# Macaron transformer layer: gated expert feed-forward, multi-head attention, gated expert feed-forward

A Trainium2 kernel in raw Bass, and a series of changes to it. Each change is traced through the code, then its result is given.

The kernel normalises 2048 tokens and runs eight gated experts, adds the result to `xt`, runs 16-head attention, and repeats the expert stage. Most operands are split into high and low parts, so the PE forms a product from several matmuls. In attention, each quad of heads is 32 steps: the PE writes scores into a ring of three two-bank PSUM slots, the DVE takes the maximum, ACT the exponential, and Pool the low part, and the PE accumulates values in banks 6 and 7. The DVE copies finished heads to `oT`, `outproj` multiplies them by `wo_sb`, and the DVE adds the result into `aT`. Counting semaphores with preset credits (`EXP0`, `LO0`, `AV0`, `O0`, `OP0`, `SUM0`) order most reuses of a bank or slot in attention.

## The inputs

The reference program's inputs, by name, type and shape:

~~~text
L0_attn_x: float32 [2, 1024, 128]
L0_attn_query_proj: float32 [16, 16, 128]
L0_attn_key_proj: float32 [16, 16, 128]
L0_attn_value_proj: float32 [16, 64, 128]
L0_attn_output_proj: float32 [128, 16, 64]
L0_ffn_Wr: float32 [128, 8]
L0_ffn_br: float32 [8]
L0_ffn_W1: float32 [8, 128, 512]
L0_ffn_b1: float32 [8, 512]
L0_ffn_W2: float32 [8, 512, 128]
L0_ffn_b2: float32 [8, 128]
~~~

## The kernel

This version passes the check below. Parts that the changes do not touch are left out, as marked.

~~~python
import concourse.bass as bass
from concourse import mybir
from contextlib import ExitStack
F32 = mybir.dt.float32
F32R = mybir.dt.float32r
ALU = mybir.AluOpType
ACT = mybir.ActivationFunctionType
AX = mybir.AxisListType
P = 128
D = 128
B, N = 2, 1024
TOK = B * N
NT = TOK // P
GR = TOK // 512
TPG = NT // GR
E, M = 8, 512
MC = M // P
H, KD, VD = 16, 16, 64
QUAD = 4
QUADS = H // QUAD
MT = N // P
LN_EPS = 1e-5
EPS = 1e-9
SCALE = float(KD) ** -0.5
PARTS = 4
C_ID, C_PRI = 0, P
C_W = P + E
def macaron_kernel(nc, x, cst, wqk, wv, wo, wr, br, w1, b1, w2, b2, out):
    ctx = ExitStack()
    with ctx:
        def sem(name):
            return ctx.enter_context(nc.semaphore(name))
        def sb(name, shape, dt, stack=ctx):
            return stack.enter_context(nc.sbuf_tensor(name, shape, dt))
        ps = ctx.enter_context(nc.psum_tensor("ps", [P, 8 * 512], F32))
        def bank(b, n=1):
            return ps[:, b * 512:(b + n) * 512]
# ... lines 38 to 79 left out
        RING = 4
        att = ExitStack()
        V = sb("V", [P, NT, H * VD], F32, att)
# ... lines 83 to 107 left out
        qkd = nc.dram_tensor("qk_parts", [2, H, 2, KD, TOK], F32, kind="Internal").ap()
        gd = [nc.dram_tensor(f"gates{f}", [P, P], F32, kind="Internal").ap() for f in range(2)]
# ... lines 110 to 130 left out
        def back_bank(n, g):
            return g % 2 if n.k == 2 else (4, 5, 0, 1)[g]
        def back_pe(pe, n, g):
            if n.k == 2 and g >= 2:
                pe.wait_ge(n.res, g - 1)
            for t in range(TPG):
                at = (g * TPG + t) * P
                last = nc.tensor.transpose(bank(back_bank(n, g))[:, t * P:(t + 1) * P], n.src[:, at:at + P], ident)
            last.then_inc(n.back, 1)
        def residual_dve(dve, n, g):
            dve.wait_ge(n.back, g + 1)
            xg = xt[:, g * TPG:(g + 1) * TPG, :]
            nc.vector.tensor_tensor(xg, xg, bank(back_bank(n, g)).rearrange("p (t d) -> p t d", d=D),
                                    ALU.add).then_inc(n.res, 1)
        def forward_pe(pe, n, g):
            pe.wait_ge(n.xn, g + 1)
            if g >= 2:
                pe.wait_ge(n.lo, g - 1)
            for t in range(TPG):
                last = nc.tensor.transpose(bank(6 + g % 2)[:, t * P:(t + 1) * P], xn[:, g % 2, t, :], ident)
            last.then_inc(n.fwd, 1)
        def norm_pe(pe, n, F):
            for g in range(GR + 1):
                if n.k == 2 and g < 2:
                    pe.wait_ge(s_sum, B * QUADS * OUTS + SUM0 - 1 + g)
                    back_pe(pe, n, g + 2)
                if g < GR:
# ... lines 158 to 166 left out
        def norm_act(act, n):
            for g in range(GR):
                high_act(act, n, g)
        def norm_pool(pool, n):
            for g in range(GR):
                r = rstd[:, g * TPG:(g + 1) * TPG]
                pool.wait_ge(n.mv, g + 1)
                nc.gpsimd.tensor_scalar(r, mv[:, g * TPG:(g + 1) * TPG, 1], LN_EPS, None, ALU.add).then_inc(n.eps, 1)
                pool.wait_ge(n.eps, g + 1)
                nc.gpsimd.tensor_tensor(r, r, mhalf[:, :], ALU.pow).then_inc(n.rstd, 1)
        def statistics_dve(dve, n, g):
            if n.src is None:
                dve.wait_ge(s_x[g], 16)
            else:
                residual_dve(dve, n, g)
                dve.wait_ge(n.res, g + 1)
            for t in range(g * TPG, (g + 1) * TPG):
                last = nc.vector.bn_stats(stats[:, t, :], xt[:, t, :])
            last.then_inc(n.st, 1)
            dve.wait_ge(n.st, g + 1)
            for t in range(g * TPG, (g + 1) * TPG):
                last = nc.vector.bn_aggr(mv[:, t, :], stats[:, t, :])
            last.then_inc(n.mv, 1)
        def scaled_dve(dve, n, g):
            dve.wait_ge(n.rstd, g + 1)
            if g >= 2:
                dve.wait_ge(n.fwd, g - 1)
            for t in range(TPG):
                a = g * TPG + t
                last = nc.vector.tensor_scalar(xn[:, g % 2, t, :], xt[:, a, :], mv[:, a, 0:1], rstd[:, a:a + 1],
                                               ALU.subtract, ALU.mult)
            last.then_inc(n.xn, 1)
        def low_dve(dve, n, g):
            cols = slice(g * 512, (g + 1) * 512)
            dve.wait_ge(n.hi, g + 1)
            nc.vector.tensor_tensor(xlo[:, cols], bank(6 + g % 2), xhi[:, cols].bitcast(F32),
                                    ALU.subtract).then_inc(n.lo, 1)
        def norm_dve(dve, n):
            done = 2 if n.k == 2 else 0
            for g in range(done, GR + 2):
                if g < GR:
                    statistics_dve(dve, n, g)
                if done <= g - 1 < GR:
                    scaled_dve(dve, n, g - 1)
                if g >= 2:
                    low_dve(dve, n, g - 2)
        class Ffn:
            def __init__(self, f, n, after):
                self.f, self.n, self.after = f, n, after
                self.logit = sem(f"f{f}_logit")
# ... lines 217 to 240 left out
        SKEW = 3
        def load_expert(q, F, e, u):
            q.dma_start(w1raw[:, u, :], w1[bass.ds(e, 1), :, :].rearrange("a p n -> (a p) n")).then_inc(F.w[u], 16)
            q.dma_start(w2raw[:, u, :], w2[bass.ds(e, 1), :, :].rearrange("a p n -> (a p) n")).then_inc(F.w[u], 16)
        def load_gates(q, F, e, u):
            src = gd[F.f].rearrange("a b -> (a b)").rearrange("(e n) -> e n", e=E)[bass.ds(e, 1), :]
            q.dma_start(gb[:, u, :], src.broadcast_to([P, TOK])).then_inc(F.gb[u], 16)
        def load_bias(q, F, e, u):
            q.dma_start(b1_sb[:, u, :], b1[bass.ds(e, 1), :, :].rearrange("a p n -> (a p) n")).then_inc(F.b1[u], 16)
        def first_weights_sync(sp, F):
            for e in range(2):
                load_expert(sp, F, e, e)
                load_bias(sp, F, e, e)
        def first_weights_act(act, F):
            act.wait_ge(F.w[0], 32)
            high_weights(F, 0)
        def first_weights_pool(pool, F):
            pool.wait_ge(F.whi, 1)
            low_weights(F, 0)
        def high_weights(F, u):
            nc.scalar.activation(w1hi[:, u, :], w1raw[:, u, :], ACT.Copy)
            nc.scalar.activation(w2hi[:, u, :], w2raw[:, u, :], ACT.Copy).then_inc(F.whi, 1)
        def low_weights(F, u):
            nc.gpsimd.tensor_tensor(w1lo[:, u, :], w1raw[:, u, :], w1hi[:, u, :].bitcast(F32), ALU.subtract)
            nc.gpsimd.tensor_tensor(w2lo[:, u, :], w2raw[:, u, :], w2hi[:, u, :].bitcast(F32),
                                    ALU.subtract).then_inc(F.wready, 1)
        def ffn_sync(sp, F):
# ... lines 268 to 272 left out
            with sp.Fori(0, E // 2 - 1) as i:
# ... lines 274 to 276 left out
                for u in range(2):
                    sp.wait_ge(F.gelu, i * 32 + 16 * (u + 1))
                    load_bias(sp, F, i * 2 + (u + 2), u)
                    sp.wait_ge(F.scaled, i * 8 + (S0 + 4 * (u + 1)))
                    load_gates(sp, F, i * 2 + (u + 2), u)
        def ffn_units(eng, body):
            body(0, True, False)
            with eng.Fori(1, E // 2 - 1) as i:
                body(i, False, False)
            body(E // 2 - 1, False, True)
        def completed(s):
            return {2 * GR - 2: (0, 1), 2 * GR - 1: (2, 3)}.get(s, ())
        def next_expert(i, s):
            return s % GR == 0 and not (isinstance(i, int) and i == E // 2 - 1 and s >= GR)
        def logits_pe(pe, F, g):
            pe.wait_ge(F.n.x32, g + 1)
            for t in range(g * TPG, (g + 1) * TPG):
                last = nc.tensor.matmul(bank(5)[:, t * E:(t + 1) * E], xf[:, t * P:(t + 1) * P], wr_sb[:, :],
                                        start=True, stop=True)
            last.then_inc(F.logit, 1)
        def ffn_pe(pe, F):
            pe.wait_ge(F.n.lo, GR)
            def hidden(i, s, mc):
                u, tt = (s // GR) % 2, s % GR
                if tt == 0 and mc == 0:
                    pe.wait_ge(F.wready, i * 2 + (s // GR + 1))
                if not (isinstance(i, int) and i == 0 and s == 0):
                    pe.wait_ge(F.gelu, i * 32 + (4 * s + mc - 3))
                w = slice(mc * P, (mc + 1) * P)
                cols = slice(tt * 512, (tt + 1) * 512)
# ... lines 307 to 309 left out
            def output(i, s, mc):
                u, tt = s // GR, s % GR
                if mc == 0:
                    pe.wait_ge(F.scaled, i * 8 + (s + S0 - 3))
                pe.wait_ge(F.lo, i * 32 + (4 * s + mc + 1 + L0))
                w = slice(mc * D, (mc + 1) * D)
                y = bank(4 + s % 4)
                nc.tensor.matmul(y, w2lo[:, u, w], hhi[:, s % 2, mc, :], start=(mc == 0), stop=False)
                nc.tensor.matmul(y, w2hi[:, u, w], hlo[:, s % 2, mc, :], start=False, stop=False)
                last = nc.tensor.matmul(y, w2hi[:, u, w], hhi[:, s % 2, mc, :], start=False, stop=(mc == MC - 1))
                if mc == MC - 1:
                    last.then_inc(F.y, 1)
            for mc in range(MC):
                hidden(0, 0, mc)
            def body(i, first, last):
                for s in range(2 * GR):
                    if first and s == 2:
                        pe.wait_ge(F.g, 1)
                        nc.tensor.transpose(bank(7)[:, 0:P], gte[:, :, :].rearrange("p e t -> p (e t)"),
                                            ident).then_inc(F.gT, 1)
                    for mc in range(MC):
                        if not (last and s == 2 * GR - 1):
                            hidden(i, s + 1, mc)
                        if first and s == 3 and mc == 0:
                            pe.wait_ge(F.gTs, 1)
                        output(i, s, mc)
                    for g in completed(s) if last else ():
                        pe.wait_ge(F.acc, A0 + GR * (E - 1) + g + 1)
                        if g == 2:
                            pe.wait_ge(F.gelu, GR * E * MC)
                        back_pe(pe, F.after, g)
            ffn_units(pe, body)
        def ffn_act(act, F):
            act.wait_ge(F.sh, 1)
            nc.scalar.activation(pr[:, :, :], pr[:, :, :], ACT.Exp).then_inc(F.ex, 1)
            def front(i, s):
                u = s // GR % 2
                if s % GR == 0:
                    act.wait_ge(F.b1[u], i * 16 + (s // (2 * GR) + 1) * 16)
                for mc in range(MC):
                    act.wait_ge(F.h, i * 32 + (4 * s + mc + 1))
                    act.wait_ge(F.lo, i * 32 + (4 * s + mc + 1))
                    nc.scalar.activation(hf[:, mc, :], bank(mc), ACT.Gelu,
                                         bias=b1_sb[:, u, mc:mc + 1]).then_inc(F.gelu, 1)
            def back(i, s):
                if next_expert(i, s):
                    u = (s // GR + 1) % 2
                    e = i * 2 + s // GR
                    act.wait_ge(F.y, e * 4 + Y0)
                    act.wait_ge(F.w[u], (i + (s // GR + 1) // 2) * 32 + 32)
                    high_weights(F, u)
            def body(i, first, last):
                for s in range(2 * GR):
                    if not (last and s == 2 * GR - 1):
                        front(i, s + 1)
                    back(i, s)
            front(0, 0)
            ffn_units(act, body)
        def ffn_pool(pool, F):
            nc.gpsimd.memset(acc[:, :], 0.0).then_inc(F.acc0, 1)
            if F.f == 0:
                first_weights_pool(pool, F)
                att_weights_pool(pool)
            def body(i, first, last):
                for s in range(2 * GR):
                    tt = s % GR
                    pool.wait_ge(F.scaled, i * 8 + (s + 1 + S0))
                    a = acc[:, tt * 512:(tt + 1) * 512]
                    nc.gpsimd.tensor_tensor(a, a, ysc[:, s % 2, :], ALU.add).then_inc(F.acc, 1)
                    if tt == GR - 2 and not last:
                        pool.wait_ge(F.whi, i * 2 + (s // GR + 3))
                        low_weights(F, s // GR)
# ... lines 382 to 385 left out
        def ffn_dve(dve, F):
# ... lines 387 to 394 left out
            nc.vector.memset(mark[:, 0 + 4 * F.f:1 + 4 * F.f], 0.0).then_inc(F.scaled, S0)
            nc.vector.memset(mark[:, 1 + 4 * F.f:2 + 4 * F.f], 0.0).then_inc(F.acc, A0)
            nc.vector.memset(mark[:, 2 + 4 * F.f:3 + 4 * F.f], 0.0).then_inc(F.y, Y0)
            nc.vector.memset(mark[:, 3 + 4 * F.f:4 + 4 * F.f], 0.0).then_inc(F.lo, L0)
            def router():
                count = [0]
                def link(ins):
                    count[0] += 1
                    ins.then_inc(F.chain, 1)
                def linked():
                    dve.wait_ge(F.chain, count[0])
                def over(t):
                    return t.unsqueeze(2).broadcast_to([P, NT, E])
# ... lines 408 to 460 left out
            def front(i, s, gates=iter(())):
                dve.wait_ge(F.y, i * 8 + (s + Y0 - 1))
                for mc in range(MC):
                    dve.wait_ge(F.gelu, i * 32 + (4 * s + mc + 1))
                    nc.vector.tensor_copy(hhi[:, s % 2, mc, :], hf[:, mc, :]).then_inc(F.hi, 1)
                    next(gates, None)
                    dve.wait_ge(F.hi, i * 32 + (4 * s + mc + 1))
                    nc.vector.tensor_tensor(hlo[:, s % 2, mc, :], hf[:, mc, :], hhi[:, s % 2, mc, :].bitcast(F32),
                                            ALU.subtract).then_inc(F.lo, 1)
                    next(gates, None)
            def back(i, s):
                u, tt = s // GR, s % GR
                if tt == 0:
                    dve.wait_ge(F.gb[u], i * 16 + 16)
                dve.wait_ge(F.y, i * 8 + (s + 1 + Y0))
                dve.wait_ge(F.acc, i * 8 + (s + A0 - 1))
                nc.vector.scalar_tensor_tensor(ysc[:, s % 2, :], bank(4 + s % 4), b2_sb[:, bass.ds(i * 2 + u, 1)],
                                               gb[:, u, tt * 512:(tt + 1) * 512], ALU.add,
                                               ALU.mult).then_inc(F.scaled, 1)
            def body(i, first, last):
                for s in range(2 * GR):
                    if not (last and s + SKEW >= 2 * GR):
                        front(i, s + SKEW)
                    back(i, s)
                    for g in completed(s) if last else ():
                        if F.f == 1:
                            residual_dve(dve, F.after, g)
                        elif g < 2:
                            statistics_dve(dve, F.after, g)
            gates = router()
            for _ in range(3):
                next(gates)
            for s in range(SKEW):
                front(0, s, gates)
            for _ in gates:
                pass
            dve.wait_ge(F.gT, 1)
            nc.vector.tensor_copy(gT[:, :], bank(7)[:, 0:P]).then_inc(F.gTs, 1)
# ... lines 499 to 519 left out
        s_rs = sem("s_rs")
        s_vsh = sem("s_vsh")
        s_vsl = sem("s_vsl")
        s_vsn = sem("s_vsn")
        s_av = sem("s_av")
        s_avh = sem("s_avh")
        s_o = sem("s_o")
        s_op = sem("s_op")
        s_sum = sem("s_sum")
        EXP0, LO0, AV0, O0, OP0, SUM0 = 3, RING, 8, 2, 4, 3
        STEPS = 4 * MT
        PST = 2 * MT
        CYCLE = 4
        WHOLE = [1]
        SPLIT = [r for r in range(CYCLE) if r not in WHOLE]
        def step(i, b, s):
            return i * STEPS + (b * QUADS * STEPS + s)
        def kind(s):
            return WHOLE if s % CYCLE in WHOLE else SPLIT
        def is_whole(s):
            return kind(s) is WHOLE
        def nth(i, b, s):
            n, per_quad = len(kind(s)), STEPS // CYCLE * len(kind(s))
            return i * per_quad + (b * QUADS * per_quad + s // CYCLE * n + kind(s).index(s % CYCLE))
        def slot_of(s):
            return nth(0, 0, s) % (2 if is_whole(s) else RING)
        def wait_slot(eng, i, b, s):
            used = s - 1
            while kind(used) is not kind(s) or slot_of(used) != slot_of(s):
                used -= 1
            eng.wait_ge(s_av, step(i, b, used + (AV0 + 1)))
        LEAD = 6
        OUTS = STEPS // MT
        def ring_slot(s):
            r = s % STEPS
            return (r + sum(x < r for x in range(LEAD % MT, STEPS, MT))) % 3
        OUT_SLOT = (LEAD % MT + 1) % 3
        def out_bank(i, b, s):
            very_last = isinstance(i, int) and b == B - 1 and s == STEPS + MT - 1
            return 2 * (ring_slot(STEPS - 1) if very_last else OUT_SLOT)
        def out_number(i, b, s):
            return i * OUTS + (b * QUADS * OUTS + (s + 1) // MT - 2)
        ROTATED = range(MT, STEPS + MT)
        def quads(eng, b, body):
            with eng.Fori(0, QUADS - 1) as i:
                body(i, b)
            body(QUADS - 1, b)
        def placed(i, b, s):
            if s >= STEPS and isinstance(i, int) and i == QUADS - 1:
                i, b, s = 0, b + 1, s - STEPS
            return (i, b, s) if b < B else None
        def head(i, b, h):
            return i * 4 + (b * H + h)
        UNITS = [(what, hg, g) for g in range(GR) for what in range(2) for hg in range(2)]
        def att_sync(sp):
            def load_pair(b, j, u):
                cols = slice(b * N, (b + 1) * N)
                for hh in range(2):
                    for part in range(2):
                        rows = slice(hh * 64 + 2 * part * KD, hh * 64 + 2 * (part + 1) * KD)
                        src = qkd[0, bass.ds(j * 2 + hh, 1), part, :, cols].broadcast_to([2, KD, N])
                        sp.dma_start(qs[rows, u, :].bitcast(F32), src).then_inc(s_pair[u], 16)
                    rows = slice(hh * 64, hh * 64 + PARTS * KD)
                    src = qkd[1, bass.ds(j * 2 + hh, 1), :, :, cols].rearrange("a c k n -> (a c k) n")
                    src = src.unsqueeze(0).broadcast_to([2, 2 * KD, N])
                    sp.dma_start(ks[rows, u, hh, :].bitcast(F32), src).then_inc(s_pair[u], 16)
            def load_wo(j, u):
                for part in range(2):
                    sp.dma_start(wo_sb[part * VD:(part + 1) * VD, 2 * u:2 * u + 2, :],
                                 wo[bass.ds(j * 2, 2), :, :].rearrange("a v d -> v a d")).then_inc(s_wo[u], 16)
            def load_values(b, j, u):
                src = V[:, b * MT:(b + 1) * MT, bass.ds(j * (2 * VD), 2 * VD)]
                sp.dma_start(vq[:, u, :, :], src).then_inc(s_vq[u], 16)
# ... lines 593 to 608 left out
            load_pair(0, 1, 1)
            sp.wait_ge(s_va, NT)
            for p in range(2):
                load_values(0, p, p)
# ... lines 613 to 616 left out
            def body(i, b):
                wrapped = isinstance(i, int)
                if wrapped and b == B - 1:
                    return
                for u in range(2):
                    sp.wait_ge(s_s, step(i, b, (u + 1) * PST))
                    if wrapped:
                        load_pair(b + 1, u, u)
                    else:
                        load_pair(b, i * 2 + (u + 2), u)
                    sp.wait_ge(s_av, step(i, b, (u + 1) * PST + AV0))
                    if wrapped:
                        load_values(b + 1, u, u)
                    else:
                        load_values(b, i * 2 + (u + 2), u)
                for u in range(2):
                    sp.wait_ge(s_op, out_number(i, b, (2 * u + 3) * MT - 1) + (1 + OP0))
                    load_wo(u if wrapped else i * 2 + (u + 2), u)
            for b in range(B):
                quads(sp, b, body)
        def att_pe(pe):
            n = norms[1]
            for g in range(2):
                forward_pe(pe, n, g)
            pe.wait_ge(s_wlo, 2)
            def values(unit):
                t, half = divmod(unit, 2)
                if unit >= 2:
                    pe.wait_ge(s_va, unit - 1)
                w = slice(half * 512, (half + 1) * 512)
                cols = slice(t * P, (t + 1) * P)
                o = bank(4 + unit % 2)
                nc.tensor.matmul(o, xlo[:, cols], wvhi[:, w], start=True, stop=False)
                nc.tensor.matmul(o, xhi[:, cols], wvlo[:, w], start=False, stop=False)
                nc.tensor.matmul(o, xhi[:, cols], wvhi[:, w], start=False, stop=True).then_inc(s_v, 1)
            for u, (what, hg, g) in enumerate(UNITS):
                if what == 0 and hg == 0:
                    pe.wait_ge(n.lo, g + 1)
                if u >= 2:
                    pe.wait_ge(s_qklo, u - 1)
                cols = slice(g * 512, (g + 1) * 512)
# ... lines 658 to 665 left out
            for unit in range(len(UNITS), 2 * NT):
                values(unit)
            pe.wait_ge(s_va, 2 * NT)
            pe.wait_ge(s_qklo, len(UNITS))
            def scores(i, b, s):
                if placed(i, b, s) is None:
                    return
                i, b, s = placed(i, b, s)
                p, r = divmod(s, PST)
                hh, m = divmod(r, MT)
                if r == 0:
                    pe.wait_ge(s_pair[p % 2], i * 96 + ((b * QUADS + p // 2) * 96 + 96))
                behind = (s - LEAD) % MT
                if behind == 3:
                    pe.wait_ge(s_sum, out_number(i, b, s - LEAD - 4) + (1 + SUM0))
                else:
                    back = 2 if behind in (1, 2) else 3
                    pe.wait_ge(s_exp, step(i, b, s + (EXP0 + 1 - back)))
                slot = ring_slot(s)
                for half in range(2):
                    last = nc.tensor.matmul(bank(2 * slot + half), ks[:, p % 2, hh, m * P:(m + 1) * P],
                                            qs[:, p % 2, half * 512:(half + 1) * 512], start=True, stop=True)
                last.then_inc(s_s, 1)
            def products(i, b, s):
                if placed(i, b, s) is None:
                    return
                i, b, s = placed(i, b, s)
                r = s % MT
                if is_whole(s):
                    pe.wait_ge(s_exp, step(i, b, s + (1 + EXP0)))
                    pe.wait_ge(s_vsn, nth(i, b, s) + 1)
                else:
                    pe.wait_ge(s_lo, nth(i, b, s) + (1 + LO0))
                    pe.wait_ge(s_vsl, nth(i, b, s) + 1)
                for half in range(2):
                    cols = slice(half * 512, (half + 1) * 512)
                    if r == 0:
                        pe.wait_ge(s_o, head(i, b, s // MT) * 2 + (half + 1))
                    if is_whole(s):
                        n = slot_of(s)
                        last = nc.tensor.matmul(bank(6 + half)[0:VD, :], vsn[:, n, :], efn[:, n, cols],
                                                start=False, stop=False)
                    else:
                        n = slot_of(s)
                        nc.tensor.matmul(bank(6 + half), vs[:, n, :], elo[:, n, cols], start=(r == 0), stop=False)
                        last = nc.tensor.matmul(bank(6 + half), vs[:, n, :], ehi[:, n, cols],
                                                start=False, stop=(r == MT - 1))
                    if half == 0 and r == MT - 1:
                        last.then_inc(s_avh, 1)
                last.then_inc(s_av, 1)
            def outproj(i, b, s):
                p, half = divmod((s + 1) // MT - 2, 2)
                n = out_number(i, b, s)
                used = s + LEAD - 1
                while placed(i, b, used) is None or 2 * ring_slot(used) != out_bank(i, b, s):
                    used -= 1
                pe.wait_ge(s_exp, step(i, b, used + (1 + EXP0)))
                pe.wait_ge(s_o, head(i, b, 2 * p + 1) * 2 + (half + 1 + O0))
                pe.wait_ge(s_wo[p], i * 32 + (b * QUADS + 1) * 32)
                for hh in range(2):
                    last = nc.tensor.matmul(bank(out_bank(i, b, s)), wo_sb[:, 2 * p + hh, :],
                                            oT[:, 2 * p + hh, half * 512:(half + 1) * 512],
                                            start=(hh == 0), stop=(hh == 1))
                last.then_inc(s_op, 1)
            def pe_step(i, b, s, out):
                if s % MT != 0:
                    scores(i, b, s + LEAD)
                products(i, b, s)
                if s % MT == MT - 1:
                    scores(i, b, s + LEAD + 1)
                if s % MT == 0 and out:
                    outproj(i, b, s - 1)
            for s in range(LEAD + 1):
                scores(0, 0, s)
            for s in range(MT + 1):
                pe_step(0, 0, s, False)
            def body(i, b):
                last = isinstance(i, int) and b == B - 1
                for s in ROTATED:
                    if last and s + 1 == STEPS - 2:
                        pe.wait_ge(s_exp, step(i, b, STEPS - 1 + EXP0))
                        for g in range(2):
                            back_pe(pe, norms[2], g)
                    pe_step(i, b, s + 1, True)
            for b in range(B):
                quads(pe, b, body)
        def att_weights_sync(sp):
            sp.dma_start(wqkraw[:, :], wqk).then_inc(s_wqk, 16)
            sp.dma_start(wvraw[:, :], wv).then_inc(s_wv, 16)
        def att_weights_act(act):
            act.wait_ge(s_wqk, 16)
            nc.scalar.activation(wqkhi[:, :], wqkraw[:, :], ACT.Copy).then_inc(s_whi, 1)
            act.wait_ge(s_wv, 16)
            nc.scalar.activation(wvhi[:, :], wvraw[:, :], ACT.Copy).then_inc(s_whi, 1)
        def att_weights_pool(pool):
            pool.wait_ge(s_whi, 1)
            nc.gpsimd.tensor_tensor(wqklo[:, :], wqkraw[:, :], wqkhi[:, :].bitcast(F32), ALU.subtract).then_inc(s_wlo, 1)
            pool.wait_ge(s_whi, 2)
            nc.gpsimd.tensor_tensor(wvlo[:, :], wvraw[:, :], wvhi[:, :].bitcast(F32), ALU.subtract).then_inc(s_wlo, 1)
        def att_act(act):
            for g in range(2):
                high_act(act, norms[1], g)
            def values(unit):
                t, half = divmod(unit, 2)
                act.wait_ge(s_v, unit + 1)
                nc.scalar.activation(V[:, t, half * 512:(half + 1) * 512], bank(4 + unit % 2),
                                     ACT.Copy).then_inc(s_va, 1)
            for n, (what, hg, g) in enumerate(UNITS):
                act.wait_ge(s_qk, n + 1)
                if n >= 4:
                    act.wait_ge(s_st[n % 4], 32 * (n // 4))
                nc.scalar.activation(sthi[:, n % 4, :], bank(2 + n % 2), ACT.Copy,
                                     scale=(SCALE, 1.0)[what]).then_inc(s_qkhi, 1)
                values(n)
                if n % 4 == 1 and g < 2:
                    high_act(act, norms[1], g + 2)
            for unit in range(len(UNITS), 2 * NT):
                values(unit)
            nc.scalar.activation(mark[:, 12:13], ident[:, 0:1], ACT.Copy).then_inc(s_exp, EXP0)
            def exps(i, b, s):
                at = placed(i, b, s)
                if at:
                    i1, b1, s1 = at
                    c = s1 % 8
                    act.wait_ge(s_max, step(i1, b1, s1 + 1))
                    if is_whole(s1):
                        wait_slot(act, i1, b1, s1)
                        e = efn[:, slot_of(s1), :]
                    else:
                        act.wait_ge(s_lo, nth(i1, b1, s1) + 1)
                        e = ef[:, slot_of(s1), :]
                    nc.scalar.activation(e, bank(2 * ring_slot(s1), 2), ACT.Exp, bias=nmax[:, c:c + 1],
                                         accum_out=esum[:, c:c + 1]).then_inc(s_exp, 1)
                if s > 0 and not is_whole(s - 1):
                    i1, b1, s1 = placed(i, b, s - 1)
                    act.wait_ge(s_exp, step(i1, b1, s1 + (1 + EXP0)))
                    wait_slot(act, i1, b1, s1)
                    n = slot_of(s1)
                    nc.scalar.activation(ehi[:, n, :], ef[:, n, :], ACT.Copy).then_inc(s_hi, 1)
            exps(0, 0, 0)
            for u in range(4):
                act.wait_ge(s_st[u], 32 * len(UNITS) // 4)
            def body(i, b):
                for s in range(STEPS):
                    exps(i, b, s + 1)
            for b in range(B):
                quads(act, b, body)
        def att_dve(dve):
            n = norms[1]
            scaled_dve(dve, n, 0)
            statistics_dve(dve, n, 2)
            scaled_dve(dve, n, 1)
            low_dve(dve, n, 0)
            statistics_dve(dve, n, 3)
            low_dve(dve, n, 1)
            scaled_dve(dve, n, 2)
            for u, (what, hg, g) in enumerate(UNITS):
                dve.wait_ge(s_qkhi, u + 1)
                nc.vector.scalar_tensor_tensor(stlo[:, u % 4, :], bank(2 + u % 2), (SCALE, 1.0)[what],
                                               sthi[:, u % 4, :].bitcast(F32), ALU.mult,
                                               ALU.subtract).then_inc(s_qklo, 1)
                if u == 1:
                    scaled_dve(dve, n, 3)
                if u % 4 == 2 and g < 2:
                    low_dve(dve, n, g + 2)
            nc.vector.memset(mark[:, 8:9], 0.0).then_inc(s_av, AV0)
            nc.vector.memset(mark[:, 9:10], 0.0).then_inc(s_lo, LO0)
            nc.vector.memset(mark[:, 10:11], 0.0).then_inc(s_op, OP0)
            nc.vector.memset(mark[:, 11:12], 0.0).then_inc(s_o, O0)
            nc.vector.memset(mark[:, 13:14], 0.0).then_inc(s_sum, SUM0)
            def front(i, b, s):
                at = placed(i, b, s)
                if at:
                    i1, b1, s1 = at
                    dve.wait_ge(s_s, step(i1, b1, s1 + 1))
                    nc.vector.tensor_reduce(nmax[:, s1 % 8:s1 % 8 + 1], bank(2 * ring_slot(s1), 2), AX.X, ALU.max,
                                            negate=True).then_inc(s_max, 1)
                def values(i, b, s):
                    h = s // MT
                    return vq[:, h // 2 % 2, s % MT, h % 2 * VD:(h % 2 + 1) * VD]
                one = placed(i, b, s - 1) if s >= 1 else None
                two = placed(i, b, s - 2) if s >= 2 else None
                if one:
                    i1, b1, s1 = one
                    c = s1 % 8
                    dve.wait_ge(s_exp, step(i1, b1, s1 + (1 + EXP0)))
                    nc.vector.reciprocal(rsum[:, c:c + 1], esum[:, c:c + 1]).then_inc(s_rs, 1)
                if two and not is_whole(two[2]):
                    i2, b2, s2 = two
                    c, n = s2 % 8, slot_of(s2)
                    dve.wait_ge(s_vsh, nth(i2, b2, s2) + 1)
                    nc.vector.scalar_tensor_tensor(vs[:, n, VD:2 * VD], values(i2, b2, s2), rsum[:, c:c + 1],
                                                   vs[:, n, 0:VD].bitcast(F32), ALU.mult,
                                                   ALU.subtract).then_inc(s_vsl, 1)
                if one:
                    c = s1 % 8
                    wait_slot(dve, i1, b1, s1)
                    dve.wait_ge(s_rs, step(i1, b1, s1 + 1))
                    if s1 % PST == 0:
                        p1 = s1 // PST
                        dve.wait_ge(s_vq[p1 % 2], i1 * 16 + (b1 * QUADS + p1 // 2 + 1) * 16)
                    if is_whole(s1):
                        dst, done = vsn[:, slot_of(s1), :], s_vsn
                    else:
                        dst, done = vs[:, slot_of(s1), 0:VD], s_vsh
                    nc.vector.tensor_scalar(dst, values(i1, b1, s1), rsum[:, c:c + 1], None,
                                            ALU.mult).then_inc(done, 1)
            AHEAD = 5
            def dve_step(i, b, s, out):
                if s % MT > 2:
                    front(i, b, s + AHEAD)
                if s % MT == MT - 1:
                    at = placed(i, b, s)
                    if at:
                        i1, b1, s1 = at
                        h = s1 // MT
                        dve.wait_ge(s_op, out_number(i1, b1, (h // 2 * 2 + 3 - QUAD) * MT - 1) + (1 + OP0))
                        for half in range(2):
                            if half == 0:
                                dve.wait_ge(s_avh, head(i1, b1, h + 1))
                            else:
                                dve.wait_ge(s_av, step(i1, b1, s1 + (1 + AV0)))
                            nc.vector.tensor_copy(oT[:, h % QUAD, half * 512:(half + 1) * 512],
                                                  bank(6 + half)).then_inc(s_o, 1)
                    for k in range(3):
                        front(i, b, s + AHEAD + 1 + k)
                    if out:
                        n, half = out_number(i, b, s), (s + 1) // MT % 2
                        dve.wait_ge(s_op, n + (1 + OP0))
                        dve.wait_ge(s_sum, n + SUM0)
                        a = aT[:, b * N + half * 512:b * N + (half + 1) * 512]
                        nc.vector.tensor_tensor(a, a, bank(out_bank(i, b, s)), ALU.add).then_inc(s_sum, 1)
            for s in range(AHEAD + 3):
                front(0, 0, s)
            for s in range(MT):
                dve_step(0, 0, s, False)
            def body(i, b):
                last = isinstance(i, int) and b == B - 1
                for s in ROTATED:
                    if last and s == STEPS - 1:
                        for g in range(2):
                            statistics_dve(dve, norms[2], g)
                    if last and s == STEPS + MT - 1:
                        for g in range(2):
                            scaled_dve(dve, norms[2], g)
                    dve_step(i, b, s, True)
            dve.wait_ge(s_a0, 1)
            for b in range(B):
                quads(dve, b, body)
        def att_pool(pool):
            nc.gpsimd.memset(aT[:, :], 0.0).then_inc(s_a0, 1)
            for u in range(4):
                pool.wait_ge(s_st[u], 32 * len(UNITS) // 4)
            def body(i, b):
                for s in range(STEPS):
                    if not is_whole(s):
                        n = slot_of(s)
                        pool.wait_ge(s_hi, nth(i, b, s) + 1)
                        wait_slot(pool, i, b, s)
                        nc.gpsimd.tensor_tensor(elo[:, n, :], ef[:, n, :], ehi[:, n, :].bitcast(F32),
                                                ALU.subtract).then_inc(s_lo, 1)
# ... lines 927 to 930 left out
        def _(sp):
            sp.dma_start(xt[:, 0:TPG, :], x_v[0]).then_inc(s_x[0], 16)
            sp.dma_start(consts[:, :], cst).then_inc(s_cst, 16)
            for g in range(1, GR):
                sp.dma_start(xt[:, g * TPG:(g + 1) * TPG, :], x_v[g]).then_inc(s_x[g], 16)
            sp.dma_start(wr_sb[:, :], wr).then_inc(s_cst, 16)
            sp.dma_start(br_sb[:, :], br.unsqueeze(0).broadcast_to([P, E])).then_inc(s_cst, 16)
            sp.dma_start(b2_sb[:, :], b2).then_inc(s_cst, 16)
            first_weights_sync(sp, ffns[0])
            att_weights_sync(sp)
            ffn_sync(sp, ffns[0])
            att_sync(sp)
            for u in range(2):
                sp.wait_ge(s_vq[u], 16 * QUADS * B)
            first_weights_sync(sp, ffns[1])
            sp.wait_ge(s_sum, B * QUADS * OUTS + SUM0)
            for u in range(4):
                sp.wait_ge(s_st[u], 32 * len(UNITS) // 4)
            ffn_sync(sp, ffns[1])
            for g in range(GR):
                sp.wait_ge(norms[3].res, g + 1)
                sp.dma_start(out_v[g], xt[:, g * TPG:(g + 1) * TPG, :]).then_inc(s_out, 16)
            sp.wait_ge(s_out, 16 * GR)
            for F in ffns:
                sp.wait_ge(F.gd, 16)
        @block.gpsimd
        def _(pool):
            nc.gpsimd.memset(mhalf[:, :], -0.5).then_inc(s_fill, 1)
            pool.wait_ge(s_fill, 1)
            nc.gpsimd.memset(ks[:, :, :, :].bitcast(F32), 0.0).then_inc(s_k0, 1)
            norm_pool(pool, norms[0])
            ffn_pool(pool, ffns[0])
            norm_pool(pool, norms[1])
            att_pool(pool)
            first_weights_pool(pool, ffns[1])
            norm_pool(pool, norms[2])
            ffn_pool(pool, ffns[1])
        @block.scalar
        def _(act):
            act.wait_ge(s_cst, 64)
            first_weights_act(act, ffns[0])
            norm_act(act, norms[0])
            att_weights_act(act)
            ffn_act(act, ffns[0])
            att_act(act)
            first_weights_act(act, ffns[1])
            norm_act(act, norms[2])
            ffn_act(act, ffns[1])
        @block.vector
        def _(dve):
            dve.wait_ge(s_cst, 64)
            norm_dve(dve, norms[0])
            ffn_dve(dve, ffns[0])
            att_dve(dve)
            norm_dve(dve, norms[2])
            ffn_dve(dve, ffns[1])
        @block.tensor
        def _(pe):
            pe.wait_ge(s_cst, 64)
            norm_pe(pe, norms[0], ffns[0])
            ffn_pe(pe, ffns[0])
            att_pe(pe)
            norm_pe(pe, norms[2], ffns[1])
            ffn_pe(pe, ffns[1])
def kernel(L0_attn_x, L0_attn_query_proj, L0_attn_key_proj, L0_attn_value_proj, L0_attn_output_proj,
           L0_ffn_Wr, L0_ffn_br, L0_ffn_W1, L0_ffn_b1, L0_ffn_W2, L0_ffn_b2):
# ... lines 997 to 1019 left out
    for name, a in arrays.items():
        a = np.ascontiguousarray(a)
        feed[f"in_{name}"] = a
        args.append(nc.dram_tensor(f"in_{name}", a.shape, F32, kind="ExternalInput").ap())
    args.append(nc.dram_tensor("out_0", (B, N, D), F32, kind="ExternalOutput").ap())
# ... lines 1025 to 1027 left out
~~~

## The check

Each version is built for the chip and then run in the instruction-level simulator with its race detector on. The run must end, and the outputs must be finite and agree with the reference within bounds. A version can fail by a data race (a PSUM bank conflict among them), a semaphore race, a deadlock, NaN or inf, wrong values, a read of memory that it has not written, or a refusal by the build. The simulator fills memory that was never written with NaN and refuses most reads of bytes that still belong to an earlier tile.

## Change 1, to the kernel above

~~~diff
--- before.py
+++ after.py
@@ -284,8 +284,6 @@
             with eng.Fori(1, E // 2 - 1) as i:
                 body(i, False, False)
             body(E // 2 - 1, False, True)
-        def completed(s):
-            return {2 * GR - 2: (0, 1), 2 * GR - 1: (2, 3)}.get(s, ())
         def next_expert(i, s):
             return s % GR == 0 and not (isinstance(i, int) and i == E // 2 - 1 and s >= GR)
         def logits_pe(pe, F, g):
@@ -333,12 +331,11 @@
                         if first and s == 3 and mc == 0:
                             pe.wait_ge(F.gTs, 1)
                         output(i, s, mc)
-                    for g in completed(s) if last else ():
-                        pe.wait_ge(F.acc, A0 + GR * (E - 1) + g + 1)
-                        if g == 2:
-                            pe.wait_ge(F.gelu, GR * E * MC)
-                        back_pe(pe, F.after, g)
             ffn_units(pe, body)
+            pe.wait_ge(F.gelu, GR * E * MC)
+            for g in range(GR):
+                pe.wait_ge(F.acc, A0 + GR * (E - 1) + g + 1)
+                back_pe(pe, F.after, g)
         def ffn_act(act, F):
             act.wait_ge(F.sh, 1)
             nc.scalar.activation(pr[:, :, :], pr[:, :, :], ACT.Exp).then_inc(F.ex, 1)
@@ -482,11 +479,6 @@
                     if not (last and s + SKEW >= 2 * GR):
                         front(i, s + SKEW)
                     back(i, s)
-                    for g in completed(s) if last else ():
-                        if F.f == 1:
-                            residual_dve(dve, F.after, g)
-                        elif g < 2:
-                            statistics_dve(dve, F.after, g)
             gates = router()
             for _ in range(3):
                 next(gates)
@@ -812,6 +804,8 @@
                 quads(act, b, body)
         def att_dve(dve):
             n = norms[1]
+            statistics_dve(dve, n, 0)
+            statistics_dve(dve, n, 1)
             scaled_dve(dve, n, 0)
             statistics_dve(dve, n, 2)
             scaled_dve(dve, n, 1)
@@ -984,6 +978,8 @@
             att_dve(dve)
             norm_dve(dve, norms[2])
             ffn_dve(dve, ffns[1])
+            for g in range(GR):
+                residual_dve(dve, norms[3], g)
         @block.tensor
         def _(pe):
             pe.wait_ge(s_cst, 64)
~~~

The change moves the `back_pe` transposes out of the last `ffn_pe` body to after `ffn_units`, and moves the matching DVE work into `att_dve` and to after `ffn_dve`. Two things are to be checked: whether the waits on `F.gelu` and `F.acc` cover every earlier use of the banks and `acc` columns that `back_pe` takes, and whether every `n.back` group meets exactly one `residual_dve`.

In the last expert the four tiles are `s` = 4 to 7, so `bank(4 + s % 4)` puts their outputs in banks 4 to 7, while ACT reads hidden results from banks 0 to 3. `back_bank` takes (4, 5, 0, 1). ACT runs 32 `front` calls of four Gelus, and `pe.wait_ge(F.gelu, GR * E * MC)` awaits all 128, so banks 0 and 1 have been read. For group g the PE awaits `A0` + 28 + g + 1 on `F.acc`. Pool makes that add only after `F.scaled`, the DVE's read of bank 4 + g. Banks 4 and 5 are therefore free, and the group's `acc` columns are final.

Each `back_pe` adds one to `n.back`, and `residual_dve` waits for g + 1. For `norms[1]`, `att_dve` calls `statistics_dve` for 0, 1, 2 and 3, each holding one `residual_dve`. For `norms[3]`, the loop after `ffn_dve` makes four calls. The PE issues all four groups of transposes before `forward_pe` awaits `n.xn`, so no wait closes on itself and each group is added once.

Verdict: it passes the check.

Result: the version passed the check.

## Change 2, on top of change 1

~~~diff
--- before.py
+++ after.py
@@ -518,7 +518,7 @@
         s_o = sem("s_o")
         s_op = sem("s_op")
         s_sum = sem("s_sum")
-        EXP0, LO0, AV0, O0, OP0, SUM0 = 3, RING, 8, 2, 4, 3
+        EXP0, LO0, AV0, O0, OP0, SUM0 = 3, RING, 8, 2, 4, 4
         STEPS = 4 * MT
         PST = 2 * MT
         CYCLE = 4
@@ -547,11 +547,11 @@
             return (r + sum(x < r for x in range(LEAD % MT, STEPS, MT))) % 3
         OUT_SLOT = (LEAD % MT + 1) % 3
         def out_bank(i, b, s):
-            very_last = isinstance(i, int) and b == B - 1 and s == STEPS + MT - 1
+            very_last = isinstance(i, int) and b == B - 1 and s == STEPS + 2 * MT - 1
             return 2 * (ring_slot(STEPS - 1) if very_last else OUT_SLOT)
         def out_number(i, b, s):
-            return i * OUTS + (b * QUADS * OUTS + (s + 1) // MT - 2)
-        ROTATED = range(MT, STEPS + MT)
+            return i * OUTS + (b * QUADS * OUTS + (s + 1) // MT - 3)
+        ROTATED = range(2 * MT, STEPS + 2 * MT)
         def quads(eng, b, body):
             with eng.Fori(0, QUADS - 1) as i:
                 body(i, b)
@@ -622,7 +622,7 @@
                     else:
                         load_values(b, i * 2 + (u + 2), u)
                 for u in range(2):
-                    sp.wait_ge(s_op, out_number(i, b, (2 * u + 3) * MT - 1) + (1 + OP0))
+                    sp.wait_ge(s_op, out_number(i, b, (2 * u + 4) * MT - 1) + (1 + OP0))
                     load_wo(u if wrapped else i * 2 + (u + 2), u)
             for b in range(B):
                 quads(sp, b, body)
@@ -706,12 +706,14 @@
                         last.then_inc(s_avh, 1)
                 last.then_inc(s_av, 1)
             def outproj(i, b, s):
-                p, half = divmod((s + 1) // MT - 2, 2)
+                p, half = divmod((s + 1) // MT - 3, 2)
                 n = out_number(i, b, s)
                 used = s + LEAD - 1
                 while placed(i, b, used) is None or 2 * ring_slot(used) != out_bank(i, b, s):
                     used -= 1
                 pe.wait_ge(s_exp, step(i, b, used + (1 + EXP0)))
+                if placed(i, b, s) is None and out_bank(i, b, s) == 2 * OUT_SLOT:
+                    pe.wait_ge(s_sum, n + SUM0)
                 pe.wait_ge(s_o, head(i, b, 2 * p + 1) * 2 + (half + 1 + O0))
                 pe.wait_ge(s_wo[p], i * 32 + (b * QUADS + 1) * 32)
                 for hh in range(2):
@@ -722,14 +724,14 @@
             def pe_step(i, b, s, out):
                 if s % MT != 0:
                     scores(i, b, s + LEAD)
+                elif out:
+                    outproj(i, b, s - 1)
                 products(i, b, s)
                 if s % MT == MT - 1:
                     scores(i, b, s + LEAD + 1)
-                if s % MT == 0 and out:
-                    outproj(i, b, s - 1)
             for s in range(LEAD + 1):
                 scores(0, 0, s)
-            for s in range(MT + 1):
+            for s in range(2 * MT + 1):
                 pe_step(0, 0, s, False)
             def body(i, b):
                 last = isinstance(i, int) and b == B - 1
@@ -873,7 +875,7 @@
                     if at:
                         i1, b1, s1 = at
                         h = s1 // MT
-                        dve.wait_ge(s_op, out_number(i1, b1, (h // 2 * 2 + 3 - QUAD) * MT - 1) + (1 + OP0))
+                        dve.wait_ge(s_op, out_number(i1, b1, (h // 2 * 2 + 4 - QUAD) * MT - 1) + (1 + OP0))
                         for half in range(2):
                             if half == 0:
                                 dve.wait_ge(s_avh, head(i1, b1, h + 1))
@@ -884,14 +886,14 @@
                     for k in range(3):
                         front(i, b, s + AHEAD + 1 + k)
                     if out:
-                        n, half = out_number(i, b, s), (s + 1) // MT % 2
+                        n, half = out_number(i, b, s), ((s + 1) // MT - 3) % 2
                         dve.wait_ge(s_op, n + (1 + OP0))
                         dve.wait_ge(s_sum, n + SUM0)
                         a = aT[:, b * N + half * 512:b * N + (half + 1) * 512]
                         nc.vector.tensor_tensor(a, a, bank(out_bank(i, b, s)), ALU.add).then_inc(s_sum, 1)
             for s in range(AHEAD + 3):
                 front(0, 0, s)
-            for s in range(MT):
+            for s in range(2 * MT):
                 dve_step(0, 0, s, False)
             def body(i, b):
                 last = isinstance(i, int) and b == B - 1
@@ -899,7 +901,7 @@
                     if last and s == STEPS - 1:
                         for g in range(2):
                             statistics_dve(dve, norms[2], g)
-                    if last and s == STEPS + MT - 1:
+                    if last and s == STEPS + 2 * MT - 1:
                         for g in range(2):
                             scaled_dve(dve, norms[2], g)
                     dve_step(i, b, s, True)
~~~

The change runs each `outproj` and its add into `aT` one head later, and places `outproj` ahead of `products` in `pe_step`. Two things are to be checked: whether the tail `outproj` calls write a bank only after its last scores and sum are read, and whether the shifted `out_number` waits keep `oT` and `wo_sb` intact until `outproj` has read them.

`ROTATED` is 16 to 47, so `outproj` runs for `s` = 23, 31, 39 and 47, numbered 0 to 3. `OUT_SLOT` is 1, which is bank 2. In the last quad slot 1 last holds scores 28, and the `used` wait covers that exp, which follows the DVE's maximum. `outproj` at 31 has no `s_sum` wait, but `products` at 31 precedes it and awaits `s_vsl` from `front` 33 in `dve_step` 28, after the add in `dve_step` 23. At 39 `placed` is None, so `n + SUM0` awaits the add of output 1. At 47 the bank is 4, and the exp of step 31 is awaited. Each write follows the last read.

For heads 0 and 1 the `s_op` wait names output -3, which is output 1 of the previous quad; for heads 2 and 3 it names -1, which is output 3. Those are the last readers of each pair of `oT` slots. `load_wo` awaits outputs 1 and 3 for its two pairs. The PE issues `outproj` at 31 before `products` at 39, which the next head 0 copy needs, so these counts arrive.

Verdict: it passes the check.

Result: the version passed the check.

## Change 3, on top of change 2

~~~diff
--- before.py
+++ after.py
@@ -736,7 +736,7 @@
             def body(i, b):
                 last = isinstance(i, int) and b == B - 1
                 for s in ROTATED:
-                    if last and s + 1 == STEPS - 2:
+                    if last and s + 1 == STEPS - 1:
                         pe.wait_ge(s_exp, step(i, b, STEPS - 1 + EXP0))
                         for g in range(2):
                             back_pe(pe, norms[2], g)
@@ -875,7 +875,7 @@
                     if at:
                         i1, b1, s1 = at
                         h = s1 // MT
-                        dve.wait_ge(s_op, out_number(i1, b1, (h // 2 * 2 + 4 - QUAD) * MT - 1) + (1 + OP0))
+                        dve.wait_ge(s_op, out_number(i1, b1, (h // 2 * 2 + 3 - QUAD) * MT - 1) + (1 + OP0))
                         for half in range(2):
                             if half == 0:
                                 dve.wait_ge(s_avh, head(i1, b1, h + 1))
~~~

The change issues the two `back_pe` calls for `norms[2]` one step later and lowers by one the `s_op` count awaited before the `oT` copies. Two things are to be checked: whether both halves of an `oT` slot are read by `outproj` before the DVE overwrites them, and whether `back_pe` still comes before anything that needs `statistics_dve` to have finished.

For heads 0 and 1 the new expression gives step -9 and output -4, so `s_op` covers only output 0 of the previous quad, although output 1 reads the same `oT` slots. For heads 2 and 3 it covers output 2, although output 3 reads them too. Outputs 1 and 3 are `outproj` at 31 and 47, issued in `pe_step` 32 and 48. The copies that overwrite the slots begin with steps 39 and 55 and await `s_avh` and `s_av` from the `products` of those steps. The Trainium skill's TensorE page says matmuls complete in program order, so these increments follow the `outproj` reads. Both halves are read in time.

`back_pe` now stands before `pe_step` 31. It awaits exps through step 30, whose maxima the DVE took by `dve_step` 23, and the preceding `products` at 30 needs `s_vsl` from `front` 32 in `dve_step` 27. The DVE enters `statistics_dve` only before `dve_step` 31. What follows it, the head 3 copies and then `outproj` at 39 which awaits them, is behind `back_pe` on the PE. No circle forms.

Verdict: it passes the check.

Result: the version passed the check.

## Change 4, on top of change 1

~~~diff
--- before.py
+++ after.py
@@ -540,7 +540,7 @@
             while kind(used) is not kind(s) or slot_of(used) != slot_of(s):
                 used -= 1
             eng.wait_ge(s_av, step(i, b, used + (AV0 + 1)))
-        LEAD = 6
+        LEAD = 5
         OUTS = STEPS // MT
         def ring_slot(s):
             r = s % STEPS
~~~

The change lowers `LEAD` from 6 to 5, which moves the PE's scores, the `ring_slot` pattern and `OUT_SLOT`. Two things are to be checked: whether bank 0, shared by `outproj` and `back_pe`, is read before each new write, and whether every `s_s` wait in `front` can be met before the DVE reaches the `s_sum` increment that `scores` awaits.

With `LEAD` 5, `OUT_SLOT` is 6 % 3 = 0, so `outproj` writes bank 0, and `back_bank` for `norms[2]` group 0 is also bank 0. Normally the next scores in slot 0 await `s_sum`. In the last quad scores 32 are not `placed`, so that wait is absent. There `outproj` at 23 fills bank 0, and the DVE's add reads it at the end of `dve_step` 23, after `front` 29, 30 and 31. The PE reaches `back_pe` before `pe_step` 30. Its `s_exp` wait covers exps through step 30, which need no DVE work later than the maximum in `front` 30. `products` at 29 is a whole step, and its `s_vsn` also comes from `front` 30. Nothing covers `front` 31 or the add.

The `s_s` waits are sound: in a full quad `front` 31 needs scores 31, issued in `pe_step` 26 after exp 29, one step before scores 32 await the add.

The transposes into bank 0 and the add's read of bank 0 are therefore unordered. PE and DVE can meet in that bank, and the add can take `back_pe`'s data in place of the output projection.

Verdict: it fails with a data race.

Result: the version failed with a data race.

~~~text
PsumBankConflict: PSUM bank conflict (core 0): DVE READ(ps) and the earlier PE WRITE(ps) both use PSUM bank 0, partitions 0-31, and nothing orders them: the earlier instruction is PE instruction #2441 and engine DVE is only synchronized with PE instructions through #2423. Two engines may not access one 2048-byte PSUM bank within the same 32-partition quadrant at the same time, reads included and whether or not their bytes overlap (here partitions 0-127 on PE and 0-127 on DVE): the bank is one single-ported RAM per partition and the hardware does not arbitrate. On trn2 the NEFF runs to completion and NRT reports TRAINIUM_NC_ERROR_TYPE_PSUM_COLLISION (NRT_EXEC_COMPLETED_WITH_ERR, code 1004), a colliding read can return corrupted data and a colliding Activation or DVE write is mostly dropped; measured for every pairing of a PE write, an Activation read or write and a DVE read or write in one block, clean across quadrants and across banks. Order the two with a semaphore wait, or put them on different banks. (neuron-cc's scheduler fences such pairs, in a pass concourse does not run; Tile serializes the accesses to each PSUM bank.)
[cut]
~~~

## Change 5, on top of change 2

~~~diff
--- before.py
+++ after.py
@@ -540,7 +540,7 @@
             while kind(used) is not kind(s) or slot_of(used) != slot_of(s):
                 used -= 1
             eng.wait_ge(s_av, step(i, b, used + (AV0 + 1)))
-        LEAD = 6
+        LEAD = 5
         OUTS = STEPS // MT
         def ring_slot(s):
             r = s % STEPS
@@ -866,7 +866,7 @@
                         dst, done = vs[:, slot_of(s1), 0:VD], s_vsh
                     nc.vector.tensor_scalar(dst, values(i1, b1, s1), rsum[:, c:c + 1], None,
                                             ALU.mult).then_inc(done, 1)
-            AHEAD = 5
+            AHEAD = 6
             def dve_step(i, b, s, out):
                 if s % MT > 2:
                     front(i, b, s + AHEAD)
~~~

The change lowers `LEAD` to 5 and raises `AHEAD` to 6, keeping the three `front` calls at the end of each head. Two things are to be checked: whether `scores` for the last of those calls can pass its `s_sum` wait before the add that follows them, and whether `outproj` and `back_pe` can share the banks of the new `OUT_SLOT`.

With `AHEAD` 6 and three calls at the head's end, `dve_step` 23 runs `front` 29, the `oT` copies, `front` 30, 31 and 32, and then the add of output 0. With `LEAD` 5, `behind` for scores 32 is 27 % 8 = 3, so `scores` awaits `s_sum` of `out_number(i, b, 23)` + 1 + `SUM0` = 0 + 1 + 4 = 5. Scores 8, 16 and 24 asked for 2, 3 and 4, which the preset 4 satisfies; 5 needs the first real add.

In the first quad the PE has passed `outproj` at 23 in `pe_step` 24 and stops at scores 32 in `pe_step` 27, with `s_sum` at 4. The DVE is in `front` 32, where `s_s` must reach 33 and stands at 32. Its add comes after that call. PE waits for DVE and DVE waits for PE.

The banks hold a second fault: `OUT_SLOT` is 0, so in the last quad `back_pe` writes bank 0 with waits that reach only `front` 30, before the add that reads the bank. The first quad never finishes, so the deadlock is met first.

Verdict: it deadlocks.

Result: the version deadlocked.

~~~text
DeadlockException: Deadlock detected!
simulate(): machine quiescent with 10 timeline(s) still parked — deadlock:
  Core 0: PE waits for DVE, DVE waits for PE.
  The program has branches, so an instruction said to be still to come may never run.
  Core 0: PE is stuck at I-7917 (Matmult, kernel.py:678): s_sum (Sem235) is 4 and must be >= 5. DVE I-4464 (TensorTensor, kernel.py:893) would add 1, but comes 9 instructions after I-4448, where DVE is stuck; 15 more instructions would add to it.
  Core 0: DVE is stuck at I-4448 (TensorReduce, kernel.py:837): s_s (Sem222) is 32 and must be >= 33. PE I-7750 (Matmult, kernel.py:678) adds 1 on each pass of its loop, and PE is stuck in that loop at I-7917; 105 more instructions would add to it.
[cut]
~~~

## Change 6, on top of change 2

~~~diff
--- before.py
+++ after.py
@@ -724,14 +724,14 @@
             def pe_step(i, b, s, out):
                 if s % MT != 0:
                     scores(i, b, s + LEAD)
-                elif out:
-                    outproj(i, b, s - 1)
                 products(i, b, s)
                 if s % MT == MT - 1:
                     scores(i, b, s + LEAD + 1)
+                if s % MT == 0 and out:
+                    outproj(i, b, s - 1)
             for s in range(LEAD + 1):
                 scores(0, 0, s)
-            for s in range(2 * MT + 1):
+            for s in range(MT + 1):
                 pe_step(0, 0, s, False)
             def body(i, b):
                 last = isinstance(i, int) and b == B - 1
@@ -866,7 +866,7 @@
                         dst, done = vs[:, slot_of(s1), 0:VD], s_vsh
                     nc.vector.tensor_scalar(dst, values(i1, b1, s1), rsum[:, c:c + 1], None,
                                             ALU.mult).then_inc(done, 1)
-            AHEAD = 5
+            AHEAD = 6
             def dve_step(i, b, s, out):
                 if s % MT > 2:
                     front(i, b, s + AHEAD)
~~~

The change puts `outproj` back after `products`, shortens the PE's prologue to `MT + 1` steps and raises `AHEAD` to 6. Two things are to be checked: whether the PE's prologue and `ROTATED` together run `pe_step` exactly once for each step, and whether the scores that `front` awaits at the new `AHEAD` can be issued before the DVE's later `s_sum` increment.

The PE's prologue runs `pe_step` 0 to 8. `ROTATED` is still `range(2 * MT, STEPS + 2 * MT)`, and the body calls `pe_step(i, b, s + 1, True)`, so its first step is 17. Steps 9 to 16 are never run. Scores 0 to 6 are issued at the start, `pe_step` 1 to 7 add 7 to 14, and `pe_step` 8 adds none. The next scores are 17 + 6 = 23, with `behind` 1 and `back` 2, so they await `s_exp` of 21 + 1 + 3 = 25.

Only 15 scores exist, so ACT finishes exps 0 to 14 and `s_exp` stands at 3 + 15 = 18. ACT then waits for `s_max` of 16. The DVE, in `dve_step` 7, has called `front` 13 and 14 and stands in `front` 15, waiting for `s_s` of 16. The only source of that increment is the PE, held at scores 23 by ACT. The circle is closed.

The new `AHEAD` adds no circle: `front` 32 in `dve_step` 23 needs scores 32, which await exp 30; the first scores that await the add are 33. The missing steps decide.

Verdict: it deadlocks.

Result: the version deadlocked.

~~~text
DeadlockException: Deadlock detected!
simulate(): machine quiescent with 11 timeline(s) still parked — deadlock:
  Core 0: ACT waits for DVE, DVE waits for PE, PE waits for ACT.
  The program has branches, so an instruction said to be still to come may never run.
  Core 0: ACT is stuck at I-2056 (RegisterAlu, just before kernel.py:791): s_max (Sem223) is 15 and must be >= 16. DVE I-4248 (TensorReduce, kernel.py:837) would add 1, but DVE is stuck at it; 112 more instructions would add to it.
  Core 0: DVE is stuck at I-4248 (TensorReduce, kernel.py:837): s_s (Sem222) is 15 and must be >= 16. PE I-7682 (Matmult, kernel.py:678) would add 1, but comes 1 instruction after I-7681, where PE is stuck; 104 more instructions would add to it.
[cut]
~~~

## Change 7, on top of change 1

~~~diff
--- before.py
+++ after.py
@@ -522,7 +522,7 @@
         STEPS = 4 * MT
         PST = 2 * MT
         CYCLE = 4
-        WHOLE = [1]
+        WHOLE = [2]
         SPLIT = [r for r in range(CYCLE) if r not in WHOLE]
         def step(i, b, s):
             return i * STEPS + (b * QUADS * STEPS + s)
@@ -628,8 +628,11 @@
                 quads(sp, b, body)
         def att_pe(pe):
             n = norms[1]
-            for g in range(2):
-                forward_pe(pe, n, g)
+            for g in range(3):
+                back_pe(pe, n, g)
+            forward_pe(pe, n, 0)
+            back_pe(pe, n, 3)
+            forward_pe(pe, n, 1)
             pe.wait_ge(s_wlo, 2)
             def values(unit):
                 t, half = divmod(unit, 2)
~~~

The change moves the whole step of each cycle from 1 to 2 and adds four `back_pe` calls for `norms[1]` to `att_pe`. Two things are to be checked: whether each group is transposed into its bank once, in step with `n.back` and the reads of `residual_dve`, and whether `wait_slot` protects every `vs`, `vsn`, `ef` and `efn` slot under the new `WHOLE`.

`ffn_pe` ends with a loop that awaits `F.acc` and calls `back_pe(pe, F.after, g)` for all four groups; for the first expert stage these are the groups of `norms[1]`. `att_pe` now transposes 0, 1, 2 and 3 again. `residual_dve` for group 0 waits only for `n.back` of 1, which the first call gives, and then reads bank 4 into `xt`. The second `back_pe(pe, n, 0)` also writes bank 4. The `n.res` wait in `back_pe` applies only to `n.k == 2`, and between the two calls the PE awaits only `F.acc`, whose DVE part, `F.scaled`, precedes the residual. The residual's read and the new transpose write are unordered, so PE and DVE can collide in bank 4.

With `WHOLE` [2] a quad holds 24 split and 8 whole steps, multiples of the 4 and 2 slots, so slot numbers continue across quads. `wait_slot` finds the fourth previous split or second previous whole step, protecting `vs`, `vsn` and `efn`; `s_lo` with `LO0` = 4 protects `ef`. That place holds. The repeated transposes race with the residual.

Verdict: it fails with a data race.

Result: the version failed with a data race.

~~~text
PsumBankConflict: PSUM bank conflict (core 0): PE WRITE(ps) and the earlier DVE READ(ps) both use PSUM bank 4, partitions 0-31, and nothing orders them: the earlier instruction is DVE instruction #373 and engine PE is only synchronized with DVE instructions through #372. Two engines may not access one 2048-byte PSUM bank within the same 32-partition quadrant at the same time, reads included and whether or not their bytes overlap (here partitions 0-127 on DVE and 0-127 on PE): the bank is one single-ported RAM per partition and the hardware does not arbitrate. On trn2 the NEFF runs to completion and NRT reports TRAINIUM_NC_ERROR_TYPE_PSUM_COLLISION (NRT_EXEC_COMPLETED_WITH_ERR, code 1004), a colliding read can return corrupted data and a colliding Activation or DVE write is mostly dropped; measured for every pairing of a PE write, an Activation read or write and a DVE read or write in one block, clean across quadrants and across banks. Order the two with a semaphore wait, or put them on different banks. (neuron-cc's scheduler fences such pairs, in a pass concourse does not run; Tile serializes the accesses to each PSUM bank.)
[cut]
~~~

## Change 8, on top of change 1

~~~diff
--- before.py
+++ after.py
@@ -521,8 +521,8 @@
         EXP0, LO0, AV0, O0, OP0, SUM0 = 3, RING, 8, 2, 4, 3
         STEPS = 4 * MT
         PST = 2 * MT
-        CYCLE = 4
-        WHOLE = [1]
+        CYCLE = 16
+        WHOLE = [1, 4, 6, 9, 13]
         SPLIT = [r for r in range(CYCLE) if r not in WHOLE]
         def step(i, b, s):
             return i * STEPS + (b * QUADS * STEPS + s)
~~~

The change lengthens the cycle of whole and split steps from 4 to 16, with five whole steps in each. Two things are to be checked: whether the slots from `slot_of` continue across quads so that `wait_slot` and the `s_lo` counts name each slot's true previous use, and whether the first and last steps of every head stay split for `start` and `stop`.

A quad of 32 steps holds two cycles, so it has 10 whole and 2 × 11 = 22 split steps. `slot_of` takes `nth(0, 0, s) % RING`, local to the quad, and 22 is not a multiple of 4. Steps 27, 28, 30 and 31 are splits 18 to 21 in slots 2, 3, 0 and 1; the next quad's step 0 takes slot 0 again. For it `wait_slot` walks back to step -5, split -4, and awaits the `products` of step 27. The exp for this step awaited `s_lo` of 23, of which 4 are preset, so Pool is known through split 18. Split 20, step 30, is the true last user of slot 0. Pool may still be reading `ehi` there when ACT's `ACT.Copy` overwrites it: a race.

Steps with residue 0 or 8 and 7 or 15 are all in `SPLIT`, so every head starts and stops on a split step.

A second fault is in the same reset: ACT put that exp in `slot_of(32)` = 2 while the copy reads `ef` slot 0. That would show only in the final values, so the unordered write is met first.

Verdict: it fails with a data race.

Result: the version failed with a data race.

~~~text
RaceCondition: Single-core race (core 0)
WRITE(ehi) without proper synchronization with prior op READ(ehi) which is Pool instruction #96, but this WRITE is only synchronized with Pool instructions through #94.
Prior Instruction I-902 :  PL TensorTensor wait:S[s_av]>=R[Pool_tmp_899] out=[dt.float32r@elo_set:[[4096, 128], [1, 1024]]] in=[dt.float32@ef_set:[[4096, 128], [1, 1024]], dt.float32@ehi_set:[[4096, 128], [1, 1024]]] op=AluOpType.subtract  update:S[s_lo]++1
Current Instruction I-1899 : ACT Activation wait:S[s_av]>=R[Activation_tmp_1895] out=[dt.float32r@ehi_set:[[4096, 128], [1, 1024]]] in=[dt.float32@ef_set:[[4096, 128], [1, 1024]], 0, 1, 0] func=ActivationFunctionType.Copy  update:S[s_hi]++1
~~~
